# A change to a kernel

A Trainium2 kernel in Tile for eight cores. Each change is traced through the code before it is run; then its result is given, and at the end why.

## The inputs

From the reference program:

~~~python
kernel_name = 'mk_adaln_d1_jaxref_r4_47b42b'
~~~

The reference program's inputs, by name, type and shape, before any split over the cores:

~~~text
L0_attn_input_: bfloat16 [4, 512, 512]
L0_attn_in_proj_w: bfloat16 [3136, 512]
L0_attn_conv1d_weight: bfloat16 [2048, 1, 4]
L0_attn_conv1d_bias: bfloat16 [2048]
L0_attn_z_bias: bfloat16 [1024]
L0_attn_D: bfloat16 [64]
L0_attn_out_proj_w: bfloat16 [512, 1024]
L0_ffn_weight: bfloat16 [512, 512]
L0_ffn_bias: bfloat16 [512]
L0_c: bfloat16 [4, 512]
L0_wmod: bfloat16 [512, 3072]
~~~

## The kernel

This version passes the check below. Parts that the changes do not touch are left out, as marked.

~~~python
import numpy as np
import ml_dtypes
import concourse.bass as bass
import concourse.tile as tile
from concourse import mybir
from concourse.libnrt import ArmIdentity
from concourse.kernels.custom_comms.operand import get_peer_info
F32 = mybir.dt.float32
BF = mybir.dt.bfloat16
AF = mybir.ActivationFunctionType
OP = mybir.AluOpType
ET = mybir.EngineType
NARMS = 128
BIG = 1.0e30
def input_shard_spec():
    ab = ("core_a", "core_b")
    return {
        "L0_attn_input_": (ab, None, None),
        "L0_c": (ab, None),
    }
I32 = mybir.dt.int32
def _consts():
    bf = ml_dtypes.bfloat16
    i = np.arange(128)
    same = (i[:, None] // 64) == (i[None, :] // 64)
# ... lines 26 to 31 left out
    ohe = np.zeros((64, 4, 128), np.float32)
# ... lines 33 to 36 left out
    roh = np.zeros((16, 8, 64), np.float32)
    for r in range(16):
        roh[r, r % 8, :] = 1.0
    lc = np.zeros((68, 2, 64), np.float32)
    for k in range(64):
        lc[k, :, k + 1:] = 0.0
        for z in range(64):
            if z > k:
                lc[k, :, z] = -BIG
    for cp in range(2):
        for hl in range(2):
            lc[64 + cp * 2 + hl, cp, :] = -1.0
    return f32c, ohe.reshape(64, 512).astype(bf), roh.reshape(16, 512).astype(bf), lc.reshape(68, 128).astype(bf)
def kernel(tc, ins, outs):
    nc = tc.nc
    x_d = ins["L0_attn_input_"]
    w_d = ins["L0_attn_in_proj_w"]
    cw_d = ins["L0_attn_conv1d_weight"]
# ... lines 55 to 57 left out
    wo_d = ins["L0_attn_out_proj_w"]
    wf_d = ins["L0_ffn_weight"]
# ... lines 60 to 66 left out
    roh_d = nc.inline_tensor(roh_np)
    lc_d = nc.inline_tensor(lc_np)
    scr = nc.dram_tensor("s_scr", (64, 512), BF)
    par_s = nc.sync.partition_id() % 2
    par_g = nc.gpsimd.partition_id() % 2
    par_p = nc.tensor.partition_id() % 2
    ds = bass.ds
# ... lines 74 to 76 left out
    def peer(arm, r):
        base = arm.logical - arm.logical % 8
        return get_peer_info(arm.pa, by_logical[base + r].pa)
    from contextlib import ExitStack
    with ExitStack() as es:
        sb = es.enter_context(tc.sbuf_pool(name="sb", bufs=1))
        wk = es.enter_context(tc.sbuf_pool(name="wk", bufs=2))
        ek = es.enter_context(tc.sbuf_pool(name="ek", bufs=4))
        ps = es.enter_context(tc.psum_pool(name="ps", bufs=8))
        rg = sb.tile([128, 2, 4, 128], BF, name="rg")
        fin = sb.tile([128, 8, 2, 512], BF, name="fin")
        cc = es.enter_context(tc.collective(replica_groups=groups, shared_outs=[rg[:], fin[:]], sems=5))
        es.enter_context(tc.manual_schedule(engines={ET.PE, ET.Activation, ET.DVE, ET.SP, ET.Pool}))
        def pf(name):
            return ps.tile([128, 512], F32, name=name, tag="b")
        def pb(name):
            return ps.tile([128, 1024], BF, name=name, tag="b")
        V, A, G = nc.vector, nc.scalar, nc.gpsimd
        x = sb.tile([128, 4, 512], BF, name="x", tag="m_x")
        x_v = x_d[0].rearrange("(t p) d -> p t d", p=128)
        cT = sb.tile([128, 4], BF, name="cT")
        A.dma_start(out=cT[:], in_=c_d[0].rearrange("(k p) -> p k", p=128))
        nc.sync.dma_start(out=x[:, 0:2], in_=x_v[:, 0:2])
        nc.sync.dma_start(out=x[:, 2:4], in_=x_v[:, 2:4])
        wn = sb.tile([128, 12, 512], BF, name="wn", tag="m_wn")
        wdt = sb.tile([32, 512], BF, name="wdt")
        def wload(dst, base, blocks, step):
            nc.sync.dma_start(
                out=dst,
                in_=w_d[ds(base + par_s * step, blocks * 128), :].rearrange("(b p) d -> p b d", p=128),
            )
        wm1 = sb.tile([128, 4, 1024], BF, name="wm1", tag="m_w1")
        wm_v = wm_d.rearrange("(k p) e -> p k e", p=128)
        nc.sync.dma_start(out=wm1[:, 0:2], in_=wm_v[:, 0:2, 0:1024])
        nc.sync.dma_start(out=wm1[:, 2:4], in_=wm_v[:, 2:4, 0:1024])
        wload(wn[:, 0:4, :], 0, 4, 512)
        nc.sync.dma_start(out=wdt[:], in_=w_d[ds(3072 + par_s * 32, 32), :])
        f32c = sb.tile([128, 512], F32, name="f32c")
        nc.sync.dma_start(out=f32c[:], in_=f32c_d[:, :])
        tri = f32c[:, 0:128]
        striu = f32c[:, 128:256]
        wload(wn[:, 4:6, :], 1024, 2, 256)
        wload(wn[:, 6:8, :], 1536, 2, 256)
        wload(wn[:, 8:12, :], 2048, 4, 512)
        R = sb.tile([84, 16, 512], BF, name="R")
        L = sb.tile([84, 16, 128], BF, name="L")
        nc.sync.dma_start(out=R[68:84], in_=roh_d[:, :].unsqueeze(1).to_broadcast([16, 16, 512]))
        lc_t = sb.tile([68, 128], BF, name="lc")
        nc.sync.dma_start(out=lc_t[:], in_=lc_d[:, :])
        ohe_t = sb.tile([64, 4, 128], BF, name="ohe")
        nc.sync.dma_start(out=ohe_t[:].rearrange("p g m -> p (g m)"), in_=ohe_d[:, :])
        cw = sb.tile([128, 8, 4], BF, name="cw")
        cbt = sb.tile([128, 8], BF, name="cbt")
        zbt = sb.tile([128, 4], BF, name="zbt")
        ident = sb.tile([128, 128], BF, name="ident")
        G.memset(ident[:], 1.0)
        G.affine_select(out=ident[:], in_=ident[:], pattern=[[-1, 128]], compare_op=OP.is_equal,
                        fill=0.0, base=0, channel_multiplier=1)
# ... lines 135 to 141 left out
        G.dma_start(out=zbt[:], in_=zb_d[ds(par_g * 512, 512)].rearrange("(b p) -> p b", p=128))
        Db = sb.tile([128, 32], BF, name="Db")
        G.dma_start(out=Db[:], in_=D_d[ds(par_g * 32, 32)].partition_broadcast(128))
        fbt = sb.tile([128, 4], BF, name="fbt")
        G.dma_start(out=fbt[:], in_=fb_d[:].rearrange("(b p) -> p b", p=128))
        raw = sb.tile([128, 8, 515], BF, name="raw")
        G.memset(raw[:, :, 0:3], 0.0)
        dg = sb.tile([128, 32, 128], BF, name="dg")
        VCONV = (1, 3, 5)
        GCONV = ()
        for (o, n) in ((4, 1), (0, 1), (6, 2), (2, 1)):
            G.affine_select(
                out=dg[:, o * 4:(o + n) * 4, :],
                in_=cw[:, o:o + n, :].rearrange("p b k -> p (b k)").unsqueeze(2).to_broadcast([128, n * 4, 128]),
                pattern=[[0, n * 4], [-1, 128]], compare_op=OP.is_equal, fill=0.0, base=0,
                channel_multiplier=1,
            )
        cbf = sb.tile([128, 8], F32, name="cbf")
        G.tensor_copy(out=cbf[:], in_=cbt[:])
        cwf = sb.tile([128, 8, 4], F32, name="cwf")
        G.tensor_copy(out=cwf[:], in_=cw[:])
        half = sb.tile([128, 4], F32, name="half")
        G.memset(half[:], -0.5)
        zbf = sb.tile([128, 4], F32, name="zbf")
        G.tensor_copy(out=zbf[:], in_=zbt[:])
        Xp = sb.tile([128, 4, 16, 64], BF, name="Xp")
        G.memset(Xp[:], 0.0)
        wmg = sb.tile([128, 4, 1024], BF, name="wmg")
        nc.sync.dma_start(out=wmg[:, :, 0:512], in_=wm_v[:, :, 1024:1536])
        nc.sync.dma_start(out=wmg[:, :, 512:1024], in_=wm_v[:, :, 2560:3072])
        won = sb.tile([128, 2, 4, 512], BF, name="won")
        wo_v = wo_d.rearrange("(b p) e -> p b e", p=128)
        nc.sync.dma_start(out=won[:, 0], in_=wo_v[:, :, ds(par_s * 512, 512)])
        nc.sync.dma_start(out=won[:, 1], in_=wo_v[:, :, ds((1 - par_s) * 512, 512)])
        wfn = sb.tile([128, 4, 512], BF, name="wfn")
        nc.sync.dma_start(out=wfn[:], in_=wf_d.rearrange("(b p) e -> p b e", p=128))
        wmb = sb.tile([128, 4, 1024], BF, name="wmb")
        nc.sync.dma_start(out=wmb[:], in_=wm_v[:, :, 1536:2560])
        xm = sb.tile([128, 2, 512], BF, name="xm")
        for r in range(2):
            nc.sync.dma_start(out=xm[:, r, :], in_=x_d[0, ds(r * 256 + par_s * 128, 128), :])
        scT = sb.tile([128, 4], BF, name="scT")
        A.activation(out=scT[:], in_=cT[:], func=AF.Silu)
        def rsqrt(mv, n, nm):
            y = sb.tile([128, n], F32, name="ry" + nm)
            m = sb.tile([128, n], F32, name="rm" + nm)
            V.tensor_scalar(out=m[:], in0=mv[:, :, 0], scalar1=-1.0, scalar2=None, op0=OP.mult)
            G.tensor_scalar(out=y[:], in0=mv[:, :, 1], scalar1=1e-5, scalar2=None, op0=OP.add)
            G.tensor_tensor(out=y[:], in0=y[:], in1=half[:, 0:n], op=OP.pow)
            G.tensor_tensor(out=m[:], in0=m[:], in1=y[:], op=OP.mult)
            return y, m
        def rsqrt_v(mv, n, nm):
            v, y, t, q, m = (sb.tile([128, n], F32, name=f"r{i}{nm}") for i in range(5))
            g = sb.tile([128, n], I32, name="rg" + nm)
# ... lines 196 to 205 left out
        def warm(n):
            junk = pf("junk")
            for _ in range(n):
                nc.tensor.matmul(junk[:, 0:128], lhsT=ident[:], rhs=ident[:], start=True, stop=True)
        def rfill(a):
            V.tensor_copy(out=R[0:64, a:a + 8].rearrange("k a (h s) -> k (a h) s", s=64),
                          in_=ident[0:64, 0:64].unsqueeze(1).to_broadcast([64, 64, 64]))
        rfill(0)
        st1 = sb.tile([128, 4, 6], F32, name="st1")
        mv1 = sb.tile([128, 4, 2], F32, name="mv1")
# ... lines 216 to 220 left out
        xn = sb.tile([128, 4, 512], BF, name="xn", tag="m_xn")
        for t in (0, 1, 2):
            V.tensor_scalar(out=xn[:, t, :], in0=x[:, t, :], scalar1=mv1[:, t, 0:1], scalar2=rs1[:, t:t + 1],
                            op0=OP.subtract, op1=OP.mult)
        for t in (3,):
            A.activation(out=xn[:, t, :], in_=x[:, t, :], func=AF.Identity, scale=rs1[:, t:t + 1], bias=nm1[:, t:t + 1])
        rfill(8)
        def evac(eng, out, in_):
            if eng is A:
                A.copy(out=out, in_=in_)
            else:
                V.tensor_copy(out=out, in_=in_)
        WT = sb.tile([128, 4, 1536], BF, name="WT")
        wtd = sb.tile([128, 4, 32], BF, name="wtd")
        def wtrans(bp, eng):
            tps = pb("wtps")
            v = tps[:].rearrange("p (b k q) -> p b k q", b=2, k=4)
            for b2 in range(2):
                for k in range(4):
                    nc.tensor.transpose(v[:, b2, k, :], wn[:, bp * 2 + b2, k * 128:(k + 1) * 128], ident[:])
            evac(eng, WT[:, :, bp * 256:(bp + 1) * 256].rearrange("p k (b q) -> p b k q", b=2), v)
        def wdt_trans():
            tpd = pb("wtps")
            vd = tpd[:, 0:128].rearrange("p (k q) -> p k q", k=4)
            for k in range(4):
                nc.tensor.transpose(vd[:, k, :], wdt[:, k * 128:(k + 1) * 128], ident[0:32, 0:32])
            A.copy(out=wtd[:], in_=vd)
        mps = pf("mps")
        def mods1(ks):
            for k in ks:
                for j in range(8):
                    nc.tensor.matmul(mps[:, j:j + 1], lhsT=wm1[:, k, j * 128:(j + 1) * 128], rhs=scT[:, k:k + 1],
                                     start=(k == 0 and j == 0), stop=(k == 3), skip_group_check=True)
# ... lines 254 to 265 left out
        mod1 = sb.tile([128, 8], F32, name="mod1")
        V.tensor_copy(out=mod1[:, 0:4], in_=mps[:, 0:4])
        V.tensor_scalar(out=mod1[:, 4:8], in0=mps[:, 4:8], scalar1=1.0, scalar2=None, op0=OP.add)
        hT = sb.tile([128, 4, 512], BF, name="hT", tag="m_h")
        for k in range(4):
            for tp in range(2):
# ... lines 272 to 275 left out
                else:
                    V.tensor_scalar(out=o, in0=hv[tp][:, :, k, :], scalar1=mod1[:, 4 + k:5 + k],
                                    scalar2=mod1[:, k:k + 1], op0=OP.mult, op1=OP.add)
        wtrans(0, A)
        wdt_trans()
        wtrans(1, A)
        V.tensor_copy(out=L[0:68], in_=lc_t[:].unsqueeze(1).to_broadcast([68, 16, 128]))
        dt = sb.tile([128, 4, 32], F32, name="dt")
        dtf = dt[:].rearrange("p t h -> p (t h)")
        def dtcalc():
            dps = pf("dps")
            dpv = dps[:, 0:128].rearrange("p (t h) -> p t h", t=4)
            for t in range(4):
                for k in range(4):
                    nc.tensor.matmul(dpv[:, t, :], lhsT=hT[:, k, t * 128:(t + 1) * 128], rhs=wtd[:, k, :],
                                     start=(k == 0), stop=(k == 3))
            A.activation(out=dtf, in_=dps[:, 0:128], func=AF.Softplus)
        vacc = {}
        cv = sb.tile([128, 8, 512], BF, name="cv")
        zs = sb.tile([128, 4, 512], BF, name="zs")
        bs = cv[:, 4:6, :]
        cs = cv[:, 6:8, :]
        def proj(e):
            p1 = pf("p1")
            for k in range(4):
                nc.tensor.matmul(p1[:], lhsT=WT[:, k, e * 128:(e + 1) * 128], rhs=hT[:, k, :], start=(k == 0), stop=(k == 3))
            if e >= 8:
                A.activation(out=zs[:, e - 8, :], in_=p1[:], func=AF.Silu, bias=zbf[:, e - 8:e - 7])
            elif e in VCONV:
                acc = wk.tile([128, 512], F32, name="acc")
                A.activation(out=acc[:], in_=p1[:], func=AF.Identity, scale=cwf[:, e, 3:4], bias=cbf[:, e:e + 1])
                for d in (1, 2, 3):
                    V.scalar_tensor_tensor(out=acc[:, d:512], in0=p1[:, 0:512 - d], scalar=cwf[:, e, 3 - d:4 - d],
                                           in1=acc[:, d:512], op0=OP.mult, op1=OP.add)
                vacc[e] = acc
            else:
                A.copy(out=raw[:, e, 3:515], in_=p1[:])
                if e in GCONV:
                    acc = sb.tile([128, 512], F32, name=f"gacc{e}")
                    G.tensor_scalar(out=acc[:], in0=raw[:, e, 3:515], scalar1=cwf[:, e, 3:4], scalar2=cbf[:, e:e + 1],
                                    op0=OP.mult, op1=OP.add)
                    for k in range(3):
                        G.scalar_tensor_tensor(out=acc[:], in0=raw[:, e, k:k + 512], scalar=cwf[:, e, k:k + 1],
                                               in1=acc[:], op0=OP.mult, op1=OP.add)
                    vacc[e] = acc
        def conv(e):
            if e in vacc:
                A.activation(out=cv[:, e, :], in_=vacc[e][:], func=AF.Silu)
                return
            p2 = pf("p2")
            for k in range(4):
                nc.tensor.matmul(p2[:], lhsT=dg[:, e * 4 + k, :], rhs=raw[:, e, k:k + 512], start=(k == 0), stop=(k == 3))
            A.activation(out=cv[:, e, :], in_=p2[:], func=AF.Silu, bias=cbf[:, e:e + 1])
        dt2 = sb.tile([128, 4, 2, 8, 4], F32, name="dt2")
        ST = sb.tile([64, 512], BF, name="ST")
        dec = sb.tile([128, 2, 4, 2, 8], F32, name="dec")
        decs = sb.tile([128, 4, 32], F32, name="decs")
        rdt = sb.tile([128, 4, 32], F32, name="rdt")
        def dup():
            for a in range(2):
                V.tensor_copy(out=dt2[:, :, a], in_=dt[:].rearrange("p t (g h) -> p t h g", g=4))
        def cums():
            sps = pf("sps")
            for t in range(4):
                nc.tensor.matmul(sps[0:64, t * 128:(t + 1) * 128],
                                 lhsT=dt2[:, t].rearrange("p a h g -> p (a h g)"), rhs=tri, start=True, stop=True)
            V.tensor_copy(out=ST[:], in_=sps[0:64, :])
            V.tensor_tensor(out=ST[32:64, :], in0=sps[32:64, :], in1=ST[32:64, :], op=OP.subtract)
            nc.sync.dma_start(out=scr[:, :], in_=ST[:])
            nc.sync.dma_start(out=L[68:84].rearrange("p a z -> p (a z)"),
                              in_=scr[:, :].rearrange("(a g) t -> a (g t)", g=4))
            for hl in range(2):
                for cp in range(2):
                    row = 64 + cp * 2 + hl
                    nc.sync.dma_start(
                        out=R[row:row + 1, :, :].rearrange("o a (h s) -> o a h s", s=64),
                        in_=bass.AP(tensor=scr, offset=hl * 16384 + cp * 64, ap=[[16384, 1], [128, 16], [2048, 8], [1, 64]]))
        tps_ = []
        def totals():
            tp_ = pf("tot")
            tps_.append(tp_)
            tv = tp_[:, 0:256].rearrange("p (c n) -> p c n", c=2)
            for cp in range(2):
                nc.tensor.matmul(tv[:, cp, :], lhsT=f32c[:, 256 + cp * 128:384 + cp * 128], rhs=dtf, start=True, stop=True)
            nc.tensor.matmul(tp_[:, 256:384], lhsT=striu, rhs=dtf, start=True, stop=True)
            for g2 in range(2):
                for cp in range(2):
                    src = tv[g2 * 64:(g2 + 1) * 64, cp, :].rearrange("p (t a b h) -> p t a b h", t=4, a=2, b=2)
                    A.activation(out=dec[g2 * 64:(g2 + 1) * 64, cp], in_=src[:, :, :, g2, :], func=AF.Exp, scale=-1.0)
            A.activation(out=decs[:].rearrange("p t h -> p (t h)"), in_=tp_[:, 256:384], func=AF.Exp, scale=-1.0)
        def recip():
            V.reciprocal(out=rdt[:], in_=dt[:])
            V.tensor_tensor(out=rdt[:], in0=rdt[:], in1=Db[:].unsqueeze(1).to_broadcast([128, 4, 32]), op=OP.mult)
        EX = sb.tile([128, 3, 4, 512], BF, name="EX", tag="m_wn")
        E = EX[:, 0]
        Xs = EX[:, 1]
        Xd = EX[:, 2]
        Bt = sb.tile([128, 4, 256], BF, name="Bt")
        def xb(t):
            xp = pb("xp")
            for j in range(6):
                nc.tensor.transpose(xp[:, j * 128:(j + 1) * 128], cv[:, j, t * 128:(t + 1) * 128], ident[:])
            xv = xp[:, 0:512].rearrange("p (h q) -> p h q", q=16)
            xq = xp[:, 0:512].rearrange("p (h a q) -> p h a q", a=2, q=16)
            pq = Xp[:, t].rearrange("p h (b q) -> p h b q", q=16)
            A.copy(out=pq[:, :, 0:4:3, :], in_=xq)
            A.copy(out=Bt[:, t, :], in_=xp[:, 512:768])
            V.tensor_tensor(out=Xs[:, t, :].rearrange("p (h q) -> p h q", q=16), in0=xv,
                            in1=decs[:, t, :].unsqueeze(2).to_broadcast([128, 32, 16]), op=OP.mult)
        def xd(t):
            pq = Xp[:, t].rearrange("p h (b q) -> p h b q", q=16)
            G.tensor_tensor(out=Xd[:, t, :].rearrange("p (h a q) -> p h a q", a=2, q=16), in0=pq[:, :, 0:4:3, :],
                            in1=rdt[:, t, :].rearrange("p (h a) -> p h a", a=2).unsqueeze(3).to_broadcast([128, 16, 2, 16]),
                            op=OP.mult)
        Gs = sb.tile([128, 4, 4, 64], BF, name="Gs")
        def gmat():
# ... lines 392 to 401 left out
            for g2 in range(2):
                A.copy(out=Gs[:].rearrange("p t (a b) s -> p t a b s", b=2)[:, :, :, g2, :],
                       in_=gp[g2][:].rearrange("p (t a s) -> p t a s", t=4, a=2))
        def expand():
            for g in range(4):
                ep = pf("ep")
                nc.tensor.matmul(ep[:], lhsT=ohe_t[:, g, :], rhs=ST[:], start=True, stop=True)
                A.activation(out=E[:, g, :], in_=ep[:], func=AF.Exp)
        mod2 = sb.tile([128, 8], F32, name="mod2")
        gfb = sb.tile([128, 4], BF, name="gfb")
        am = sb.tile([128, 4], F32, name="am")
        agb = sb.tile([128, 4], F32, name="agb")
        sg = sb.tile([128, 4, 512], BF, name="sg", tag="m_xn")
        bw = sb.tile([128, 4, 512], BF, name="bw", tag="m_x")
        WoT = sb.tile([128, 8, 512], BF, name="WoT", tag="m_w1")
        bwT = sb.tile([128, 4, 512], BF, name="bwT")
        gate = sb.tile([128, 8], F32, name="gate")
        sgn = sb.tile([128, 8], F32, name="sgn")
        def modsg():
# ... lines 421 to 428 left out
            G.tensor_tensor(out=gate[:], in0=gate[:], in1=sgn[:], op=OP.mult)
            G.tensor_scalar(out=gate[:], in0=gate[:], scalar1=0.25, scalar2=None, op0=OP.max)
            G.tensor_tensor(out=gate[:], in0=gate[:], in1=sgn[:], op=OP.mult)
            G.tensor_tensor(out=gfb[:], in0=gate[:, 4:8], in1=fbt[:], op=OP.mult)
        def modsb():
            mb = pf("mb")
            for k in range(4):
                for j in range(8):
                    nc.tensor.matmul(mb[:, j:j + 1], lhsT=wmb[:, k, j * 128:(j + 1) * 128], rhs=scT[:, k:k + 1],
                                     start=(k == 0 and j == 0), stop=(k == 3), skip_group_check=True)
            V.tensor_copy(out=mod2[:, 0:4], in_=mb[:, 0:4])
            V.tensor_scalar(out=mod2[:, 4:8], in0=mb[:, 4:8], scalar1=1.0, scalar2=None, op0=OP.add)
        def wscale():
            for b in range(4):
                V.tensor_scalar(out=won[:, :, b, :], in0=won[:, :, b, :], scalar1=gate[:, b:b + 1], scalar2=None, op0=OP.mult)
        def absmean():
            for b in range(4):
                V.tensor_reduce(out=am[:, b:b + 1], in_=wfn[:, b, :], axis=mybir.AxisListType.X,
                                op=OP.add, apply_absolute_value=True)
        def bscale():
            G.tensor_tensor(out=agb[:], in0=am[:], in1=gate[:, 4:8], op=OP.mult)
            G.tensor_scalar(out=agb[:], in0=agb[:], scalar1=1.0 / 256.0, scalar2=None, op0=OP.mult)
            V.tensor_scalar(out=sg[:], in0=wfn[:], scalar1=0.0, scalar2=0.5, op0=OP.is_ge, op1=OP.subtract)
            for b in range(4):
                V.tensor_scalar(out=bw[:, b, :], in0=sg[:, b, :], scalar1=agb[:, b:b + 1], scalar2=None, op0=OP.mult)
        def wo_trans(i, eng):
            tps = pb("wtps")
            v = tps[:].rearrange("p (j q) -> p j q", j=2)
            for j2 in range(2):
                j = i * 2 + j2
                for b in range(4):
                    nc.tensor.transpose(v[:, j2, b * 128:(b + 1) * 128],
                                        won[:, j // 4, b, (j % 4) * 128:(j % 4 + 1) * 128], ident[:])
            evac(eng, WoT[:, i * 2:i * 2 + 2, :], v)
        def bw_trans(i, eng):
            tps = pb("wtps")
            v = tps[:].rearrange("p (j q) -> p j q", j=2)
            for j2 in range(2):
                for b in range(4):
                    nc.tensor.transpose(v[:, j2, b * 128:(b + 1) * 128],
                                        bw[:, b, (i * 2 + j2) * 128:(i * 2 + j2 + 1) * 128], ident[:])
            evac(eng, bwT[:, i * 2:i * 2 + 2, :], v)
        gt = sb.tile([128, 4, 4, 128], BF, name="gt", tag="m_h")
        oc = sb.tile([128, 2, 512], BF, name="oc")
        S = [sb.tile([128, 2, 128], BF, name=f"S{c}") for c in range(8)]
        G.memset(S[0][:], 0.0)
        Ms = {}
        def delta(t):
            M = wk.tile([128, 4, 8, 64], BF, name="M")
            Ms[t] = M
            for g in range(4):
                dl = pf("dl")
                nc.tensor.matmul(dl[:], lhsT=L[:, g * 4 + t, :], rhs=R[:, g * 4 + t, :], start=True, stop=True)
                eL = ek.tile([128, 8, 64], BF, name="eL")
                A.activation(out=eL[:].rearrange("p h s -> p (h s)"), in_=dl[:], func=AF.Exp)
                V.tensor_tensor(out=M[:, g], in0=eL[:],
                                in1=Gs[:, t, g, :].unsqueeze(1).to_broadcast([128, 8, 64]), op=OP.mult)
        def states(t):
            for cp in range(2):
                c = 2 * t + cp
                if c < 7:
                    sp = pf("sp")
                    spv = sp[:, 0:256].rearrange("p (a q) -> p a q", a=2)
                    for g in range(4):
                        g2, a = g % 2, g // 2
                        nc.tensor.matmul(spv[g2 * 64:(g2 + 1) * 64, a, :],
                                         lhsT=Bt[cp * 64:(cp + 1) * 64, t, g * 64:(g + 1) * 64],
                                         rhs=Xs[cp * 64:(cp + 1) * 64, t, g * 128:(g + 1) * 128],
                                         start=True, stop=True)
                    tm = wk.tile([128, 2, 128], F32, name="tm")
                    eng = V if c < 3 else G
                    add = spv
                    if eng is G:
                        se = sb.tile([128, 2, 128], F32, name=f"se{c}")
                        A.copy(out=se[:], in_=spv)
                        add = se[:]
                    eng.tensor_tensor(
                        out=tm[:].rearrange("p a (h q) -> p (a h) q", q=16),
                        in0=S[c][:].rearrange("p a (h q) -> p (a h) q", q=16),
                        in1=dec[:, cp, t].rearrange("p a h -> p (a h)").unsqueeze(2).to_broadcast([128, 16, 16]),
                        op=OP.mult)
                    eng.tensor_tensor(out=S[c + 1][:], in0=tm[:], in1=add, op=OP.add)
        def outs_(t):
            M = Ms[t]
            yd = [pf("yd") for _ in range(2)]
            for cp in range(2):
                for g in range(4):
                    nc.tensor.matmul(yd[cp][:, g * 64:(g + 1) * 64], lhsT=Xd[:, t, g * 128:(g + 1) * 128],
                                     rhs=ident[:, cp * 64:(cp + 1) * 64], start=(g == 0), stop=False, skip_group_check=True)
            for g in range(4):
                for a in range(2):
                    for j in range(4):
                        h = g * 8 + j * 2 + a
                        for cp in range(2):
                            nc.tensor.matmul(
                                yd[cp][32 * j:32 * j + 32, g * 64:(g + 1) * 64],
                                lhsT=Xp[cp * 64:(cp + 1) * 64, t, h // 2, a * 32:a * 32 + 32],
                                rhs=M[cp * 64:(cp + 1) * 64, g, j * 2 + a, :],
                                start=False, stop=(g == 3 and a == 1), skip_group_check=True)
            yo = [pf("yo") for _ in range(2)]
            for cp in range(2):
                c = 2 * t + cp
                tk = slice(c * 64, c * 64 + 64)
                for g in range(4):
                    g2, a = g % 2, g // 2
                    o = (cp * 2 + a) * 64
                    nc.tensor.matmul(yo[g2][:, o:o + 64], lhsT=S[c][g2 * 64:(g2 + 1) * 64, a, :],
                                     rhs=cs[g2 * 64:(g2 + 1) * 64, a, tk], start=True, stop=True)
            t1 = wk.tile([128, 4, 2, 64], F32, name="t1")
            t2 = wk.tile([128, 4, 128], BF, name="t2")
            for g2 in range(2):
                V.tensor_tensor(
                    out=t1[:].rearrange("p (a b) c s -> p a b c s", b=2)[:, :, g2],
                    in0=yo[g2][:, 0:256].rearrange("p (c a s) -> p a c s", c=2, a=2),
                    in1=E[:, g2::2, t * 128:(t + 1) * 128].rearrange("p a (c s) -> p a c s", c=2),
                    op=OP.mult)
            for cp in range(2):
                V.tensor_tensor(out=t2[:, :, cp * 64:(cp + 1) * 64], in0=t1[:, :, cp, :],
                                in1=yd[cp][:, 0:256].rearrange("p (g s) -> p g s", g=4), op=OP.add)
            V.tensor_tensor(out=gt[:, t], in0=t2[:], in1=zs[:, :, t * 128:(t + 1) * 128], op=OP.mult)
        def exchange(r):
            for arm in tc.SwitchCoreId([ET.Pool], n=NARMS):
                me = arm.logical % 8
                p = peer(arm, me ^ 1)
                cc.remote_dma(rg[:, r], gt[:, 2 * r + 1 - me % 2], remote_sem=cc.sems[r],
                              pid=p.peer_pid, routing_id=p.peer_routing_id, dma_engine_mask=p.peer_dma_mask)
            cc.wait_inc(cc.sems[r], 16, acquire=[rg[:, r]])
        ops = {}
        def outproj(r, part):
            if part == 0:
                ops[r] = pf("op")
                nc.tensor.matmul(ops[r][:], lhsT=ident[:], rhs=xm[:, r, :], start=True, stop=False, skip_group_check=True)
                for j in range(4):
                    nc.tensor.matmul(ops[r][:], lhsT=gt[:, ds(par_p + 2 * r, 1), j, :].rearrange("p a q -> p (a q)"),
                                     rhs=WoT[:, j, :], start=False, stop=False, skip_group_check=True)
            else:
                for j in range(4):
                    nc.tensor.matmul(ops[r][:], lhsT=rg[:, r, j, :], rhs=WoT[:, 4 + j, :], start=False, stop=True,
                                     skip_group_check=True)
        tl = {}
        def stats(r):
            op = ops[r]
            st = sb.tile([128, 6], F32, name=f"st2{r}")
            mv = sb.tile([128, 2], F32, name=f"mv2{r}")
# ... lines 573 to 576 left out
        def normT(r):
            op = ops[r]
            mv, rs, nm = tl[r]
            x2 = wk.tile([128, 512], BF, name="x2")
# ... lines 581 to 585 left out
            h2 = wk.tile([128, 4, 128], BF, name="h2")
# ... lines 587 to 621 left out
        proj(0)
        dtcalc()
        dup()
        proj(1)
        proj(2)
        totals()
        cums()
        wtrans(2, V)
        proj(3)
        wtrans(3, V)
        proj(4)
        conv(1)
        proj(5)
        conv(4)
        recip()
        proj(6)
        modsg()
        conv(0)
        proj(7)
        conv(3)
        conv(6)
        wtrans(4, V)
        conv(7)
        conv(5)
        wtrans(5, V)
        gmat()
        proj(8)
        wscale()
        conv(2)
        xb(0)
        proj(9)
        xb(1)
        wo_trans(0, V)
        proj(10)
        xb(2)
        xb(3)
        proj(11)
        absmean()
        delta(0)
        bscale()
        states(0)
        states(1)
        expand()
        xd(0)
        xd(1)
        states(2)
        states(3)
        wo_trans(1, V)
        delta(1)
        xd(2)
        xd(3)
        wo_trans(2, V)
        outs_(0)
        bw_trans(0, V)
        delta(2)
        outs_(1)
        exchange(0)
        wo_trans(3, V)
        modsb()
        delta(3)
        bw_trans(1, V)
        outs_(2)
        outproj(0, 0)
        outs_(3)
        exchange(1)
        outproj(0, 1)
# ... lines 688 to 703 left out
~~~

## The check

Each version is built for the chip and then run in the instruction-level simulator with its race detector on. The run must end, and the outputs must be finite and agree with the reference within bounds. A version can fail by a data race, a semaphore race, a deadlock, NaN or inf, wrong values, a read of memory that it has not written, or a refusal by the build. The simulator fills memory that was never written with NaN and refuses most reads of bytes that still belong to an earlier tile. Tile gives a tile its slot at its first write; tiles of one tag take their slots in the order in which the code first writes them, while other ready work may be reordered; a deadlock over slots is found when the kernel is built. The race detector takes semaphore waits and drains, with what follows from them, as order. Queue order serves between TensorE's matmuls and transposes, except in the row-tile case below; on another engine it does not order a compute instruction's write after an earlier compute instruction's read, whatever the distance. It also counts as data races, when nothing orders them, two engines on one PSUM bank and 32-partition quadrant, reads included; two matmuls from different row tiles of one tiling mode into one bank and quadrant; and two Pool instructions in which different Q7 cores both read or both write the same 16 partitions, the cores being counted from each operand's start partition. A wait on an engine's compute instruction covers its earlier compute instructions. Most reads of SBUF or PSUM bytes last written under another tensor's name are refused, padding included.

## Change 1, to the kernel above

~~~diff
--- before.py
+++ after.py
@@ -46,7 +46,8 @@
     for cp in range(2):
         for hl in range(2):
             lc[64 + cp * 2 + hl, cp, :] = -1.0
-    return f32c, ohe.reshape(64, 512).astype(bf), roh.reshape(16, 512).astype(bf), lc.reshape(68, 128).astype(bf)
+    roh = np.repeat(roh[:, :, None, :], 16, axis=2)
+    return f32c, ohe.reshape(64, 512).astype(bf), roh.reshape(16, 8192).astype(bf), lc.reshape(68, 128).astype(bf)
 def kernel(tc, ins, outs):
     nc = tc.nc
     x_d = ins["L0_attn_input_"]
@@ -81,7 +82,8 @@
     with ExitStack() as es:
         sb = es.enter_context(tc.sbuf_pool(name="sb", bufs=1))
         wk = es.enter_context(tc.sbuf_pool(name="wk", bufs=2))
-        ek = es.enter_context(tc.sbuf_pool(name="ek", bufs=4))
+        ek = es.enter_context(tc.sbuf_pool(name="ek", bufs=3))
+        el = es.enter_context(tc.sbuf_pool(name="el", bufs=8))
         ps = es.enter_context(tc.psum_pool(name="ps", bufs=8))
         rg = sb.tile([128, 2, 4, 128], BF, name="rg")
         fin = sb.tile([128, 8, 2, 512], BF, name="fin")
@@ -109,8 +111,9 @@
         wm_v = wm_d.rearrange("(k p) e -> p k e", p=128)
         nc.sync.dma_start(out=wm1[:, 0:2], in_=wm_v[:, 0:2, 0:1024])
         nc.sync.dma_start(out=wm1[:, 2:4], in_=wm_v[:, 2:4, 0:1024])
-        wload(wn[:, 0:4, :], 0, 4, 512)
+        wload(wn[:, 0:2, :], 0, 2, 512)
         nc.sync.dma_start(out=wdt[:], in_=w_d[ds(3072 + par_s * 32, 32), :])
+        wload(wn[:, 2:4, :], 256, 2, 512)
         f32c = sb.tile([128, 512], F32, name="f32c")
         nc.sync.dma_start(out=f32c[:], in_=f32c_d[:, :])
         tri = f32c[:, 0:128]
@@ -118,9 +121,9 @@
         wload(wn[:, 4:6, :], 1024, 2, 256)
         wload(wn[:, 6:8, :], 1536, 2, 256)
         wload(wn[:, 8:12, :], 2048, 4, 512)
-        R = sb.tile([84, 16, 512], BF, name="R")
+        R = sb.tile([84, 8, 16, 64], BF, name="R")
         L = sb.tile([84, 16, 128], BF, name="L")
-        nc.sync.dma_start(out=R[68:84], in_=roh_d[:, :].unsqueeze(1).to_broadcast([16, 16, 512]))
+        nc.sync.dma_start(out=R[68:84].rearrange("p h a s -> p (h a s)"), in_=roh_d[:, :])
         lc_t = sb.tile([68, 128], BF, name="lc")
         nc.sync.dma_start(out=lc_t[:], in_=lc_d[:, :])
         ohe_t = sb.tile([64, 4, 128], BF, name="ohe")
@@ -144,12 +147,12 @@
         G.dma_start(out=Db[:], in_=D_d[ds(par_g * 32, 32)].partition_broadcast(128))
         fbt = sb.tile([128, 4], BF, name="fbt")
         G.dma_start(out=fbt[:], in_=fb_d[:].rearrange("(b p) -> p b", p=128))
-        raw = sb.tile([128, 8, 515], BF, name="raw")
+        raw = sb.tile([128, 8, 515], BF, name="raw", tag="m_raw")
         G.memset(raw[:, :, 0:3], 0.0)
         dg = sb.tile([128, 32, 128], BF, name="dg")
-        VCONV = (1, 3, 5)
+        VCONV = (0, 2, 4)
         GCONV = ()
-        for (o, n) in ((4, 1), (0, 1), (6, 2), (2, 1)):
+        for (o, n) in ((1, 1), (3, 1), (5, 3)):
             G.affine_select(
                 out=dg[:, o * 4:(o + n) * 4, :],
                 in_=cw[:, o:o + n, :].rearrange("p b k -> p (b k)").unsqueeze(2).to_broadcast([128, n * 4, 128]),
@@ -167,19 +170,19 @@
         Xp = sb.tile([128, 4, 16, 64], BF, name="Xp")
         G.memset(Xp[:], 0.0)
         wmg = sb.tile([128, 4, 1024], BF, name="wmg")
+        won = sb.tile([128, 2, 4, 512], BF, name="won")
+        wo_v = wo_d.rearrange("(b p) e -> p b e", p=128)
+        wfn = sb.tile([128, 4, 512], BF, name="wfn")
+        xm = sb.tile([128, 2, 512], BF, name="xm")
         nc.sync.dma_start(out=wmg[:, :, 0:512], in_=wm_v[:, :, 1024:1536])
         nc.sync.dma_start(out=wmg[:, :, 512:1024], in_=wm_v[:, :, 2560:3072])
-        won = sb.tile([128, 2, 4, 512], BF, name="won")
-        wo_v = wo_d.rearrange("(b p) e -> p b e", p=128)
-        nc.sync.dma_start(out=won[:, 0], in_=wo_v[:, :, ds(par_s * 512, 512)])
-        nc.sync.dma_start(out=won[:, 1], in_=wo_v[:, :, ds((1 - par_s) * 512, 512)])
-        wfn = sb.tile([128, 4, 512], BF, name="wfn")
-        nc.sync.dma_start(out=wfn[:], in_=wf_d.rearrange("(b p) e -> p b e", p=128))
-        wmb = sb.tile([128, 4, 1024], BF, name="wmb")
-        nc.sync.dma_start(out=wmb[:], in_=wm_v[:, :, 1536:2560])
-        xm = sb.tile([128, 2, 512], BF, name="xm")
-        for r in range(2):
-            nc.sync.dma_start(out=xm[:, r, :], in_=x_d[0, ds(r * 256 + par_s * 128, 128), :])
+        def late1():
+            nc.sync.dma_start(out=won[:, 0], in_=wo_v[:, :, ds(par_s * 512, 512)])
+        def late2():
+            nc.sync.dma_start(out=wfn[:], in_=wf_d.rearrange("(b p) e -> p b e", p=128))
+            nc.sync.dma_start(out=won[:, 1], in_=wo_v[:, :, ds((1 - par_s) * 512, 512)])
+            for r in range(2):
+                nc.sync.dma_start(out=xm[:, r, :], in_=x_d[0, ds(r * 256 + par_s * 128, 128), :])
         scT = sb.tile([128, 4], BF, name="scT")
         A.activation(out=scT[:], in_=cT[:], func=AF.Silu)
         def rsqrt(mv, n, nm):
@@ -208,7 +211,7 @@
             for _ in range(n):
                 nc.tensor.matmul(junk[:, 0:128], lhsT=ident[:], rhs=ident[:], start=True, stop=True)
         def rfill(a):
-            V.tensor_copy(out=R[0:64, a:a + 8].rearrange("k a (h s) -> k (a h) s", s=64),
+            V.tensor_copy(out=R[0:64, a:a + 4].rearrange("k h a s -> k (h a) s"),
                           in_=ident[0:64, 0:64].unsqueeze(1).to_broadcast([64, 64, 64]))
         rfill(0)
         st1 = sb.tile([128, 4, 6], F32, name="st1")
@@ -224,7 +227,7 @@
                             op0=OP.subtract, op1=OP.mult)
         for t in (3,):
             A.activation(out=xn[:, t, :], in_=x[:, t, :], func=AF.Identity, scale=rs1[:, t:t + 1], bias=nm1[:, t:t + 1])
-        rfill(8)
+        rfill(4)
         def evac(eng, out, in_):
             if eng is A:
                 A.copy(out=out, in_=in_)
@@ -238,6 +241,8 @@
             for b2 in range(2):
                 for k in range(4):
                     nc.tensor.transpose(v[:, b2, k, :], wn[:, bp * 2 + b2, k * 128:(k + 1) * 128], ident[:])
+            if eng is None:
+                return v
             evac(eng, WT[:, :, bp * 256:(bp + 1) * 256].rearrange("p k (b q) -> p b k q", b=2), v)
         def wdt_trans():
             tpd = pb("wtps")
@@ -278,7 +283,7 @@
                                     scalar2=mod1[:, k:k + 1], op0=OP.mult, op1=OP.add)
         wtrans(0, A)
         wdt_trans()
-        wtrans(1, A)
+        wtrans(1, V)
         V.tensor_copy(out=L[0:68], in_=lc_t[:].unsqueeze(1).to_broadcast([68, 16, 128]))
         dt = sb.tile([128, 4, 32], F32, name="dt")
         dtf = dt[:].rearrange("p t h -> p (t h)")
@@ -295,37 +300,35 @@
         zs = sb.tile([128, 4, 512], BF, name="zs")
         bs = cv[:, 4:6, :]
         cs = cv[:, 6:8, :]
+        pj = {}
         def proj(e):
-            p1 = pf("p1")
+            pj[e] = p1 = pf("p1")
             for k in range(4):
                 nc.tensor.matmul(p1[:], lhsT=WT[:, k, e * 128:(e + 1) * 128], rhs=hT[:, k, :], start=(k == 0), stop=(k == 3))
+        def take(e):
+            p1 = pj[e]
             if e >= 8:
                 A.activation(out=zs[:, e - 8, :], in_=p1[:], func=AF.Silu, bias=zbf[:, e - 8:e - 7])
             elif e in VCONV:
-                acc = wk.tile([128, 512], F32, name="acc")
+                acc = ek.tile([128, 512], F32, name="acc")
                 A.activation(out=acc[:], in_=p1[:], func=AF.Identity, scale=cwf[:, e, 3:4], bias=cbf[:, e:e + 1])
-                for d in (1, 2, 3):
-                    V.scalar_tensor_tensor(out=acc[:, d:512], in0=p1[:, 0:512 - d], scalar=cwf[:, e, 3 - d:4 - d],
-                                           in1=acc[:, d:512], op0=OP.mult, op1=OP.add)
                 vacc[e] = acc
             else:
                 A.copy(out=raw[:, e, 3:515], in_=p1[:])
-                if e in GCONV:
-                    acc = sb.tile([128, 512], F32, name=f"gacc{e}")
-                    G.tensor_scalar(out=acc[:], in0=raw[:, e, 3:515], scalar1=cwf[:, e, 3:4], scalar2=cbf[:, e:e + 1],
-                                    op0=OP.mult, op1=OP.add)
-                    for k in range(3):
-                        G.scalar_tensor_tensor(out=acc[:], in0=raw[:, e, k:k + 512], scalar=cwf[:, e, k:k + 1],
-                                               in1=acc[:], op0=OP.mult, op1=OP.add)
-                    vacc[e] = acc
+        def vconv(e):
+            acc = vacc[e]
+            for d in (1, 2, 3):
+                V.scalar_tensor_tensor(out=acc[:, d:512], in0=pj[e][:, 0:512 - d], scalar=cwf[:, e, 3 - d:4 - d],
+                                       in1=acc[:, d:512], op0=OP.mult, op1=OP.add)
         def conv(e):
+            pj[e] = p2 = pf("p2")
+            for k in range(4):
+                nc.tensor.matmul(p2[:], lhsT=dg[:, e * 4 + k, :], rhs=raw[:, e, k:k + 512], start=(k == 0), stop=(k == 3))
+        def silu(e):
             if e in vacc:
                 A.activation(out=cv[:, e, :], in_=vacc[e][:], func=AF.Silu)
-                return
-            p2 = pf("p2")
-            for k in range(4):
-                nc.tensor.matmul(p2[:], lhsT=dg[:, e * 4 + k, :], rhs=raw[:, e, k:k + 512], start=(k == 0), stop=(k == 3))
-            A.activation(out=cv[:, e, :], in_=p2[:], func=AF.Silu, bias=cbf[:, e:e + 1])
+            else:
+                A.activation(out=cv[:, e, :], in_=pj[e][:], func=AF.Silu, bias=cbf[:, e:e + 1])
         dt2 = sb.tile([128, 4, 2, 8, 4], F32, name="dt2")
         ST = sb.tile([64, 512], BF, name="ST")
         dec = sb.tile([128, 2, 4, 2, 8], F32, name="dec")
@@ -342,14 +345,13 @@
             V.tensor_copy(out=ST[:], in_=sps[0:64, :])
             V.tensor_tensor(out=ST[32:64, :], in0=sps[32:64, :], in1=ST[32:64, :], op=OP.subtract)
             nc.sync.dma_start(out=scr[:, :], in_=ST[:])
+            late1()
             nc.sync.dma_start(out=L[68:84].rearrange("p a z -> p (a z)"),
                               in_=scr[:, :].rearrange("(a g) t -> a (g t)", g=4))
-            for hl in range(2):
-                for cp in range(2):
-                    row = 64 + cp * 2 + hl
-                    nc.sync.dma_start(
-                        out=R[row:row + 1, :, :].rearrange("o a (h s) -> o a h s", s=64),
-                        in_=bass.AP(tensor=scr, offset=hl * 16384 + cp * 64, ap=[[16384, 1], [128, 16], [2048, 8], [1, 64]]))
+            for cp in range(2):
+                nc.sync.dma_start(
+                    out=R[64 + cp * 2:66 + cp * 2].rearrange("o h a s -> o (h a) s"),
+                    in_=bass.AP(tensor=scr, offset=cp * 64, ap=[[16384, 2], [128, 128], [1, 64]]))
         tps_ = []
         def totals():
             tp_ = pf("tot")
@@ -366,22 +368,22 @@
         def recip():
             V.reciprocal(out=rdt[:], in_=dt[:])
             V.tensor_tensor(out=rdt[:], in0=rdt[:], in1=Db[:].unsqueeze(1).to_broadcast([128, 4, 32]), op=OP.mult)
-        EX = sb.tile([128, 3, 4, 512], BF, name="EX", tag="m_wn")
-        E = EX[:, 0]
-        Xs = EX[:, 1]
-        Xd = EX[:, 2]
+        E = sb.tile([128, 4, 512], BF, name="E", tag="m_xn")
+        XX = sb.tile([128, 2, 4, 512], BF, name="XX", tag="m_wn")
+        Xs = XX[:, 0]
+        Xd = XX[:, 1]
         Bt = sb.tile([128, 4, 256], BF, name="Bt")
-        def xb(t):
+        def xb(t, eb=None):
             xp = pb("xp")
             for j in range(6):
                 nc.tensor.transpose(xp[:, j * 128:(j + 1) * 128], cv[:, j, t * 128:(t + 1) * 128], ident[:])
             xv = xp[:, 0:512].rearrange("p (h q) -> p h q", q=16)
             xq = xp[:, 0:512].rearrange("p (h a q) -> p h a q", a=2, q=16)
             pq = Xp[:, t].rearrange("p h (b q) -> p h b q", q=16)
-            A.copy(out=pq[:, :, 0:4:3, :], in_=xq)
-            A.copy(out=Bt[:, t, :], in_=xp[:, 512:768])
             V.tensor_tensor(out=Xs[:, t, :].rearrange("p (h q) -> p h q", q=16), in0=xv,
                             in1=decs[:, t, :].unsqueeze(2).to_broadcast([128, 32, 16]), op=OP.mult)
+            A.copy(out=Bt[:, t, :], in_=xp[:, 512:768])
+            A.copy(out=pq[:, :, 0:4:3, :], in_=xq)
         def xd(t):
             pq = Xp[:, t].rearrange("p h (b q) -> p h b q", q=16)
             G.tensor_tensor(out=Xd[:, t, :].rearrange("p (h a q) -> p h a q", a=2, q=16), in0=pq[:, :, 0:4:3, :],
@@ -411,7 +413,6 @@
         gfb = sb.tile([128, 4], BF, name="gfb")
         am = sb.tile([128, 4], F32, name="am")
         agb = sb.tile([128, 4], F32, name="agb")
-        sg = sb.tile([128, 4, 512], BF, name="sg", tag="m_xn")
         bw = sb.tile([128, 4, 512], BF, name="bw", tag="m_x")
         WoT = sb.tile([128, 8, 512], BF, name="WoT", tag="m_w1")
         bwT = sb.tile([128, 4, 512], BF, name="bwT")
@@ -430,7 +431,13 @@
             G.tensor_scalar(out=gate[:], in0=gate[:], scalar1=0.25, scalar2=None, op0=OP.max)
             G.tensor_tensor(out=gate[:], in0=gate[:], in1=sgn[:], op=OP.mult)
             G.tensor_tensor(out=gfb[:], in0=gate[:, 4:8], in1=fbt[:], op=OP.mult)
+        wm_ = []
+        def late3():
+            wmb = sb.tile([128, 4, 1024], BF, name="wmb", tag="m_raw")
+            nc.sync.dma_start(out=wmb[:], in_=wm_v[:, :, 1536:2560])
+            wm_.append(wmb)
         def modsb():
+            wmb = wm_[0]
             mb = pf("mb")
             for k in range(4):
                 for j in range(8):
@@ -442,15 +449,15 @@
             for b in range(4):
                 V.tensor_scalar(out=won[:, :, b, :], in0=won[:, :, b, :], scalar1=gate[:, b:b + 1], scalar2=None, op0=OP.mult)
         def absmean():
+            junk = sb.tile([128, 512], BF, name="ajunk")
             for b in range(4):
-                V.tensor_reduce(out=am[:, b:b + 1], in_=wfn[:, b, :], axis=mybir.AxisListType.X,
-                                op=OP.add, apply_absolute_value=True)
+                A.activation(out=junk[:], in_=wfn[:, b, :], func=AF.Abs, accum_out=am[:, b:b + 1])
         def bscale():
             G.tensor_tensor(out=agb[:], in0=am[:], in1=gate[:, 4:8], op=OP.mult)
             G.tensor_scalar(out=agb[:], in0=agb[:], scalar1=1.0 / 256.0, scalar2=None, op0=OP.mult)
-            V.tensor_scalar(out=sg[:], in0=wfn[:], scalar1=0.0, scalar2=0.5, op0=OP.is_ge, op1=OP.subtract)
+            V.tensor_scalar(out=bw[:], in0=wfn[:], scalar1=0.0, scalar2=0.5, op0=OP.is_ge, op1=OP.subtract)
             for b in range(4):
-                V.tensor_scalar(out=bw[:, b, :], in0=sg[:, b, :], scalar1=agb[:, b:b + 1], scalar2=None, op0=OP.mult)
+                V.tensor_scalar(out=bw[:, b, :], in0=bw[:, b, :], scalar1=agb[:, b:b + 1], scalar2=None, op0=OP.mult)
         def wo_trans(i, eng):
             tps = pb("wtps")
             v = tps[:].rearrange("p (j q) -> p j q", j=2)
@@ -473,43 +480,56 @@
         S = [sb.tile([128, 2, 128], BF, name=f"S{c}") for c in range(8)]
         G.memset(S[0][:], 0.0)
         Ms = {}
+        NV = 3
+        eLs = {}
         def delta(t):
+            for g in range(4):
+                dl = pf("dl")
+                nc.tensor.matmul(dl[:], lhsT=L[:, g * 4 + t, :], rhs=R[:, :, g * 4 + t, :], start=True, stop=True)
+                eL = eLs[t, g] = el.tile([128, 8, 64], BF, name="eL")
+                A.activation(out=eL[:].rearrange("p h s -> p (h s)"), in_=dl[:], func=AF.Exp)
+        def mmul(t):
             M = wk.tile([128, 4, 8, 64], BF, name="M")
             Ms[t] = M
             for g in range(4):
-                dl = pf("dl")
-                nc.tensor.matmul(dl[:], lhsT=L[:, g * 4 + t, :], rhs=R[:, g * 4 + t, :], start=True, stop=True)
-                eL = ek.tile([128, 8, 64], BF, name="eL")
-                A.activation(out=eL[:].rearrange("p h s -> p (h s)"), in_=dl[:], func=AF.Exp)
-                V.tensor_tensor(out=M[:, g], in0=eL[:],
+                V.tensor_tensor(out=M[:, g], in0=eLs[t, g][:],
                                 in1=Gs[:, t, g, :].unsqueeze(1).to_broadcast([128, 8, 64]), op=OP.mult)
-        def states(t):
+        sps_ = {}
+        def states(c):
+            t, cp = c // 2, c % 2
+            sp = pf("sp")
+            spv = sps_[c] = sp[:, 0:256].rearrange("p (a q) -> p a q", a=2)
+            for g in range(4):
+                g2, a = g % 2, g // 2
+                nc.tensor.matmul(spv[g2 * 64:(g2 + 1) * 64, a, :],
+                                 lhsT=Bt[cp * 64:(cp + 1) * 64, t, g * 64:(g + 1) * 64],
+                                 rhs=Xs[cp * 64:(cp + 1) * 64, t, g * 128:(g + 1) * 128],
+                                 start=True, stop=True)
+            if c >= NV:
+                se = sb.tile([128, 2, 128], F32, name=f"se{c}")
+                A.copy(out=se[:], in_=spv)
+                sps_[c] = se[:]
+        def chain(c):
+            t, cp = c // 2, c % 2
+            tm = wk.tile([128, 2, 128], F32, name="tm")
+            eng = V if c < NV else G
+            eng.tensor_tensor(
+                out=tm[:].rearrange("p a (h q) -> p (a h) q", q=16),
+                in0=S[c][:].rearrange("p a (h q) -> p (a h) q", q=16),
+                in1=dec[:, cp, t].rearrange("p a h -> p (a h)").unsqueeze(2).to_broadcast([128, 16, 16]),
+                op=OP.mult)
+            eng.tensor_tensor(out=S[c + 1][:], in0=tm[:], in1=sps_[c], op=OP.add)
+        def outs_(t):
+            M = Ms[t]
+            yo = [pf("yo") for _ in range(2)]
             for cp in range(2):
                 c = 2 * t + cp
-                if c < 7:
-                    sp = pf("sp")
-                    spv = sp[:, 0:256].rearrange("p (a q) -> p a q", a=2)
-                    for g in range(4):
-                        g2, a = g % 2, g // 2
-                        nc.tensor.matmul(spv[g2 * 64:(g2 + 1) * 64, a, :],
-                                         lhsT=Bt[cp * 64:(cp + 1) * 64, t, g * 64:(g + 1) * 64],
-                                         rhs=Xs[cp * 64:(cp + 1) * 64, t, g * 128:(g + 1) * 128],
-                                         start=True, stop=True)
-                    tm = wk.tile([128, 2, 128], F32, name="tm")
-                    eng = V if c < 3 else G
-                    add = spv
-                    if eng is G:
-                        se = sb.tile([128, 2, 128], F32, name=f"se{c}")
-                        A.copy(out=se[:], in_=spv)
-                        add = se[:]
-                    eng.tensor_tensor(
-                        out=tm[:].rearrange("p a (h q) -> p (a h) q", q=16),
-                        in0=S[c][:].rearrange("p a (h q) -> p (a h) q", q=16),
-                        in1=dec[:, cp, t].rearrange("p a h -> p (a h)").unsqueeze(2).to_broadcast([128, 16, 16]),
-                        op=OP.mult)
-                    eng.tensor_tensor(out=S[c + 1][:], in0=tm[:], in1=add, op=OP.add)
-        def outs_(t):
-            M = Ms[t]
+                tk = slice(c * 64, c * 64 + 64)
+                for g in range(4):
+                    g2, a = g % 2, g // 2
+                    o = (cp * 2 + a) * 64
+                    nc.tensor.matmul(yo[g2][:, o:o + 64], lhsT=S[c][g2 * 64:(g2 + 1) * 64, a, :],
+                                     rhs=cs[g2 * 64:(g2 + 1) * 64, a, tk], start=True, stop=True)
             yd = [pf("yd") for _ in range(2)]
             for cp in range(2):
                 for g in range(4):
@@ -525,15 +545,6 @@
                                 lhsT=Xp[cp * 64:(cp + 1) * 64, t, h // 2, a * 32:a * 32 + 32],
                                 rhs=M[cp * 64:(cp + 1) * 64, g, j * 2 + a, :],
                                 start=False, stop=(g == 3 and a == 1), skip_group_check=True)
-            yo = [pf("yo") for _ in range(2)]
-            for cp in range(2):
-                c = 2 * t + cp
-                tk = slice(c * 64, c * 64 + 64)
-                for g in range(4):
-                    g2, a = g % 2, g // 2
-                    o = (cp * 2 + a) * 64
-                    nc.tensor.matmul(yo[g2][:, o:o + 64], lhsT=S[c][g2 * 64:(g2 + 1) * 64, a, :],
-                                     rhs=cs[g2 * 64:(g2 + 1) * 64, a, tk], start=True, stop=True)
             t1 = wk.tile([128, 4, 2, 64], F32, name="t1")
             t2 = wk.tile([128, 4, 128], BF, name="t2")
             for g2 in range(2):
@@ -619,68 +630,104 @@
                     p = peer(arm, 0)
                     cc.remote_dma(fin[:, me, r, c0:c1], oc[:, r, c0:c1], remote_sem=cc.sems[n],
                                   pid=p.peer_pid, routing_id=p.peer_routing_id, dma_engine_mask=p.peer_dma_mask)
-        proj(0)
         dtcalc()
         dup()
+        proj(0)
+        take(0)
         proj(1)
+        totals()
+        vconv(0)
+        cums()
+        take(1)
+        late2()
         proj(2)
-        totals()
-        cums()
+        take(2)
         wtrans(2, V)
+        vconv(2)
         proj(3)
+        take(3)
         wtrans(3, V)
         proj(4)
-        conv(1)
+        take(4)
+        vconv(4)
         proj(5)
-        conv(4)
+        take(5)
+        expand()
         recip()
         proj(6)
+        take(6)
         modsg()
-        conv(0)
         proj(7)
+        take(7)
+        wscale()
+        delta(0)
+        conv(1)
         conv(3)
+        silu(0)
+        silu(2)
+        silu(4)
+        wo_trans(0, V)
+        conv(5)
+        silu(1)
+        wtrans(4, V)
         conv(6)
-        wtrans(4, V)
+        silu(3)
         conv(7)
-        conv(5)
+        late3()
+        silu(5)
         wtrans(5, V)
+        silu(6)
+        wo_trans(1, V)
+        silu(7)
+        xb(0)
+        proj(8)
+        take(8)
         gmat()
-        proj(8)
-        wscale()
-        conv(2)
-        xb(0)
+        xd(0)
+        xb(1)
+        states(0)
+        chain(0)
+        mmul(0)
         proj(9)
-        xb(1)
-        wo_trans(0, V)
+        take(9)
+        states(1)
+        chain(1)
+        xb(2)
+        xd(1)
         proj(10)
-        xb(2)
+        take(10)
         xb(3)
         proj(11)
+        take(11)
         absmean()
-        delta(0)
+        states(2)
+        chain(2)
+        outs_(0)
+        delta(1)
+        states(3)
+        states(4)
+        states(5)
+        states(6)
+        chain(3)
+        xd(2)
+        chain(4)
+        chain(5)
+        mmul(1)
+        delta(2)
+        wo_trans(2, V)
+        chain(6)
+        xd(3)
         bscale()
-        states(0)
-        states(1)
-        expand()
-        xd(0)
-        xd(1)
-        states(2)
-        states(3)
-        wo_trans(1, V)
-        delta(1)
-        xd(2)
-        xd(3)
-        wo_trans(2, V)
-        outs_(0)
+        outs_(1)
+        mmul(2)
+        delta(3)
         bw_trans(0, V)
-        delta(2)
-        outs_(1)
+        wo_trans(3, V)
+        outs_(2)
+        mmul(3)
         exchange(0)
-        wo_trans(3, V)
         modsb()
-        delta(3)
-        bw_trans(1, V)
-        outs_(2)
+        bw_trans(1, A)
         outproj(0, 0)
         outs_(3)
         exchange(1)
~~~

### Trace

1. Hunks in order.
- `_consts`: `roh` is repeated to (16,8,16,64) and returned as (16,8192).
- Pools: `ek` goes to 3 buffers and a new `el` has 8.
- `wload` of blocks 0..3 is split in two around the `wdt` load.
- `R` becomes [84, 8, 16, 64], with a new constant load, `rfill`, scratch loads and `delta` operand.
- `raw` gets tag `m_raw`, which `wmb` later shares.
- `VCONV` becomes (0,2,4) and the `dg` blocks change to match.
- Loads of `won`, `wfn`, `xm` and `wmb` move into `late1`, `late2`, `late3`.
- `proj`/`take`/`vconv` and `conv`/`silu` are split. `acc` moves to `ek`.
- `E` goes to tag `m_xn`; `XX` (Xs, Xd) takes `m_wn`; `sg` goes, and `bw` is scaled in place.
- `absmean` moves to ScalarE with `accum_out`.
- `delta`/`mmul` and `states`/`chain` are split; `yo` is issued before `yd`.
- The main sequence is reordered.

2. Layout of `R`, constant rows. `roh[r, r % 8, :] = 1.0` depends on h alone, so repeating over the 16 values of a keeps the content. `R[68:84]` flattened as `p (h a s)` is 16 by 8·16·64 = 8192, and the source is 16 by 8192. `rfill(0)` and `rfill(4)` each fill 4·16 = 64 blocks of 64 columns, so h 0..7 is covered. Rows 0..63 and 68..83 are complete.

3. Rows 64..67. The old source was `offset=hl*16384 + cp*64` with h step 2048 and a step 128. The new pattern is `[[16384, 2], [128, 128], [1, 64]]`, with index h·16+a stepping 128, so h steps 16·128 = 2048. First trip (h=0,a=0): offset cp·64. Middle (h=3,a=5): 6144+640 = 53·128. Last (7,15): 127·128 = 16256, plus 64+63 gives 16383, inside one half of the 64·512 scratch. The destination partitions 64+2cp and 65+2cp match `64 + cp * 2 + hl`. The same numbers land.

4. `rhs=R[:, :, g*4+t, :]` is [84, 8, 64] with an h step of 1024 elements, against `dl[:]` of [128, 512]. Is that legal? It has 512 moving columns, later dims are steps within the partition, the output is one bank, and 1024 fits the step field. The element counts agree. Whether the builder insists on equal rank cannot be read from these lines; this is the one matmul operand of new form. No printed line refuses it.

5. SBUF space, per partition. Added: `el` 8·1024 = 8192, `acc` in `ek` 3·2048 = 6144, `ajunk` 1024. Removed: `eL` in `ek` 4096, `acc` in `wk` 4096, separate `wmb` 8192. The net is −1024 bytes. `R`, `m_wn` and `m_xn` keep their sizes (`XX` 8192 in 12288; `E` 4096 in 4096).

6. Shared tags.
- `m_raw`: raw's last reader is `conv(7)`, and `late3()` follows it. The DMA waits for earlier PE work only, and it writes all 4096 elements of `wmb` before `modsb` reads them.
- `m_wn`: wn's last reader is `wtrans(5, V)`; `XX` is first written in `xb(0)`, later.
- `m_xn`: xn is consumed by the transposes feeding `hT`, before `dtcalc()`; `E` is written in `expand()`. Those transposes are in a part left out, but `hv` feeds `hT` ahead of any projection.
- `m_h`: `gt` is first written in `outs_(0)`, after `proj(11)`.
- `m_x`: `bw` follows x's last normalisation read.
Every claim points backward in code order.

7. Does every consumer follow its producer? `take` is called for 0..11. `vconv` gets 0, 2, 4; `conv` gets 1, 3, 5, 6, 7; `silu` gets 0, 2, 4, 1, 3, 5, 6, 7. `dg` is built for 1, 3 and 5..7, exactly the blocks `conv` reads. `gmat()` comes after `silu(7)`. `xb(0)` follows every `silu` it needs (0..5). `states(6)` reads t=3 after `xb(3)`. `outs_(0)` needs S[0], S[1], `xd(0)`, `mmul(0)`: all earlier. `outs_(1)` needs S[2], S[3] from `chain(1)`, `chain(2)`, and `mmul(1)`. `outs_(2)` follows `chain(3)`, `chain(4)`, `xd(2)`, `mmul(2)`. `outs_(3)` follows `chain(6)`, `xd(3)`, `mmul(3)`. WoT pairs 0..3 and bwT pairs 0..1 are all produced.

8. PSUM slots, 8 with one tag. Early on, `p1` of `proj(0)` is held over `proj(1)` and `tot` until `vconv(0)`: three live. In the convolution stretch, `conv(1)`, `conv(3)`, `wo_trans(0, V)` and `conv(5)` make four before `silu(1)` frees one. At `outs_(0)` there are two `yo` and two `yd`, then `delta(1)` takes four, then `states(3)` needs a ninth. It waits for either VectorE's reads in `outs_(0)` or ScalarE's exponentials, both earlier in code. No slot waits for a release that lies behind the waiter.

9. SBUF rotation. `el`: `delta(0)` and `delta(1)` fill 8; `delta(2)` needs those of t=0, released by `mmul(0)`; `delta(3)` needs t=1, released by `mmul(1)`, which stands before `delta(2)`. `M` has two: `mmul(2)` needs M of t=0, read last in `outs_(0)`; `mmul(3)` needs t=1, read in `outs_(1)`. Three `acc` in three `ek` buffers need no reuse among themselves. `tm` alternates and is consumed at once. No cycle.

10. PSUM sharing. In `xb`, VectorE now reads `xp` before ScalarE; Tile orders same-bank accesses of two engines, so only the direction flips. `vconv` reads `p1` after ScalarE's `acc`, through a data dependency as well. Row tiles: `states(c)` uses one row half cp for its bank; `yo[g2]` uses row half g2 for its own bank; in `yd[cp]` the half-row matmuls all use cp. No bank receives two row halves in one mode. Moving `yo` ahead of `yd` touches separate tiles.

11. GpSimd and PSUM: `chain(c)` runs on Pool for c ≥ 3, and `states` with `c >= NV` replaces `sps_[c]` by the SBUF copy `se`. For c = 0..2 VectorE reads PSUM. The new Pool order keeps full 128-partition operands, so the cores' shares coincide.

12. `absmean`: the accumulator output sums the fp32 results along the free dim, as the Trainium skill states for ACTIVATE; `am` is fp32, four separate columns. By the Trainium skill, abs appears in every table set. The sum of |w| equals the old reduction. `ajunk` is rewritten by one engine, and Tile tracks that. `bw` holds ±0.5, exact in bf16, before the in-place scaling by `agb`, so the arithmetic is the old one.

13. Loads. `wload(wn[:, 2:4, :], 256, 2, 512)` reads rows 256+512·par, the continuation of the first half. `late1` stands after the scratch store and before `wscale`; `late2` precedes `wscale`, `absmean` and `outproj`. SP meets only waits on earlier VectorE and PE work. The scratch loads still follow the scratch store. `exchange(0)` now follows `outs_(2)`; its reads `gt[0]`, `gt[1]` are earlier, and all cores run the same order.

14. Weighing. The index changes preserve values, space shrinks slightly, and slot claims point backward. The riskiest new access is the strided three-dimensional `rhs=R[:, :, g*4+t, :]`; 8·64 = 512 against `dl[:]` closes its size, with the builder's rank check as the remaining doubt (a refusal if it fails). Next is the `m_raw` reuse, closed by `late3()` after `conv(7)`. The forecast is a pass.

Verdict before the run: it passes the check (chance of passing: 77 in 100).

### Result

The version passed the check.

## Why change 1 passed

A near version deadlocked:

~~~text
concourse.bass_interp.DeadlockException: Deadlock detected!
Tile EX_371 (needed by I-510, InstActivation from kernel.py::411) is waiting for a slot of tag 'm_wn' of pool 'sb' (bufs=1); all of that tag's slots are held by wn_131.
Tile dl_586 (needed by I-587, InstMatmult from kernel.py::489) is waiting for a slot of tag 'b' of pool 'ps' (bufs=8); all of that tag's slots are held by dl_578, dl_582, ep_508, ep_511, ep_514, ep_517, p1_522, p1_568.
Tile wmb_644 (needed by I-645, InstDMACopy from kernel.py::438) is waiting for a slot of tag 'm_raw' of pool 'sb' (bufs=1); all of that tag's slots are held by raw_168.
[cut]
~~~

From that version to this one:

~~~diff
--- before.py
+++ after.py
@@ -369,8 +369,8 @@
             V.reciprocal(out=rdt[:], in_=dt[:])
             V.tensor_tensor(out=rdt[:], in0=rdt[:], in1=Db[:].unsqueeze(1).to_broadcast([128, 4, 32]), op=OP.mult)
-        EX = sb.tile([128, 3, 4, 512], BF, name="EX", tag="m_wn")
-        E = EX[:, 0]
-        Xs = EX[:, 1]
-        Xd = EX[:, 2]
+        E = sb.tile([128, 4, 512], BF, name="E", tag="m_xn")
+        XX = sb.tile([128, 2, 4, 512], BF, name="XX", tag="m_wn")
+        Xs = XX[:, 0]
+        Xd = XX[:, 1]
         Bt = sb.tile([128, 4, 256], BF, name="Bt")
         def xb(t, eb=None):
@@ -414,5 +414,4 @@
         am = sb.tile([128, 4], F32, name="am")
         agb = sb.tile([128, 4], F32, name="agb")
-        sg = sb.tile([128, 4, 512], BF, name="sg", tag="m_xn")
         bw = sb.tile([128, 4, 512], BF, name="bw", tag="m_x")
         WoT = sb.tile([128, 8, 512], BF, name="WoT", tag="m_w1")
@@ -457,7 +456,7 @@
             G.tensor_tensor(out=agb[:], in0=am[:], in1=gate[:, 4:8], op=OP.mult)
             G.tensor_scalar(out=agb[:], in0=agb[:], scalar1=1.0 / 256.0, scalar2=None, op0=OP.mult)
-            V.tensor_scalar(out=sg[:], in0=wfn[:], scalar1=0.0, scalar2=0.5, op0=OP.is_ge, op1=OP.subtract)
+            V.tensor_scalar(out=bw[:], in0=wfn[:], scalar1=0.0, scalar2=0.5, op0=OP.is_ge, op1=OP.subtract)
             for b in range(4):
-                V.tensor_scalar(out=bw[:, b, :], in0=sg[:, b, :], scalar1=agb[:, b:b + 1], scalar2=None, op0=OP.mult)
+                V.tensor_scalar(out=bw[:, b, :], in0=bw[:, b, :], scalar1=agb[:, b:b + 1], scalar2=None, op0=OP.mult)
         def wo_trans(i, eng):
             tps = pb("wtps")
~~~

The place that could break is `expand()`, moved ahead of `delta(0)`, `wtrans(4, V)` and `wtrans(5, V)`. Its first Exp writes `E`, so the tag of `E` decides. Here `E` has tag `m_xn`. Its earlier tenant `xn` is normalised before `dtcalc()`; its last readers stand in lines left out, likely the transposes behind `hv`. `XX`, first written in `xb(0)` after `wtrans(5, V)`, takes `m_wn`.

In the near version `E` was part of `EX`, tag `m_wn`, still held by `wn_131`. The message shows I-510, an activation, waiting for that slot. ScalarE stops there, so `ep_508`, `ep_511`, `ep_514`, `ep_517`, `p1_522`, `p1_568`, `dl_578` and `dl_582` keep all 8 PSUM slots. `dl_586` finds none, and TensorE, likely in code order under `manual_schedule`, never reaches the two `wtrans` calls that would release `wn`. The `wmb_644` wait is likely a consequence: `conv(7)` lies behind the same stop.

The `bw` hunks belong to the move: `sg` in `m_xn` would be written in `bscale()` while `E` is read until `outs_(3)` (not run).

The deciding rule, a slot given at first write, is in the check's text. In the kernel before the change `expand()` followed `wtrans(5, V)`, which protected the shared tag.

On a chip. No chip run of this version is shown, and a pass in the simulator leaves that open.

The trace in hindsight. The forecast was right. Step 6 decided it: `XX` first written after `wtrans(5, V)`, `E` after `xn`. It did not say that `expand()` now precedes `wtrans(4, V)`, nor why `sg` had to go, and step 8 never counted the four `ep` tiles. It leaned on left-out readers of `xn`.

Step 6, "waits for earlier PE work only", is false: `raw` is also written by `G.memset` and `A.copy`, and a release depends on all accessors. Step 13, "SP meets only waits on earlier VectorE and PE work", is false: the loads from `scr` wait on the store's DMA.

Step 5's sum recounts: 15360 added, 16384 removed, −1024. The pass settles step 4's doubt on the builder's rank check.

To carry over. When a call that first writes a tile of a shared single-slot tag is moved earlier, check that the last reader of the tag's current tenant still stands before it, and that no later tile of the new tag is written while it is live.
